# A change to a kernel

A Trainium2 kernel in raw Bass. Each change is traced through the code before it is run; then its result is given, and at the end why.

## The inputs

The reference program's inputs, by name, type and shape:

~~~text
x: float32 [256, 1024]
src: int32 [8192]
dst: int32 [8192]
L0_gnn_W_hh: float32 [2048, 1024]
L0_gnn_b_hh: float32 [1024]
L0_gnn_W_oo: float32 [2048, 1024]
L0_gnn_b_oo: float32 [1024]
L0_gnn_W_ho: float32 [2048, 1024]
L0_gnn_b_ho: float32 [1024]
L0_gnn_W_a: float32 [1024, 1]
L0_gnn_b_a: float32 [1]
L0_gnn_W_hn: float32 [2048, 1024]
L0_gnn_b_hn: float32 [1024]
L0_gnn_W_on: float32 [2048, 1024]
L0_gnn_b_on: float32 [1024]
L1_gnn_W: float32 [1024, 1024]
L1_gnn_a: float32 [1, 2048]
~~~

## The kernel

This version passes the check below. Parts that the changes do not touch are left out, as marked.

~~~python
from contextlib import ExitStack
import concourse.bass as bass
from concourse import mybir
P = 128
N = 256
D = 1024
E = 8192
NH = 64
E_HH, E_OO = 128, 640
E_ST = E_HH + E_OO
E_HO = E - E_ST
JH = E_HO // P
JS = JH // 2
JO = E_OO // P
Q = 64
# ... lines 16 to 21 left out
KC = D // P
NS = 4
NB = 4
SLOPE, EPS_L1, EPS_LN = 0.1, 1e-5, 1e-5
# ... lines 26 to 34 left out
def gnn_two_layers(nc, x, src, dst, W_hh, b_hh, W_oo, b_oo, W_ho, b_ho, W_a, b_a, W_hn, b_hn, W_on, b_on,
                   L1_W, L1_a, out):
    ctx = ExitStack()
    with ctx:
        def sb(name, shape, dt=F32, stack=ctx):
            return stack.enter_context(nc.sbuf_tensor(name, shape, dt))
        def sem(name):
            return ctx.enter_context(nc.semaphore(name))
        x_nat = sb("x_nat", [P, 2, D])
        xT_hi = sb("xT_hi", [P, KC, N], F32R)
        xT_lo = sb("xT_lo", [P, KC, N], F32R)
# ... lines 46 to 48 left out
        lo_in_raw = sb("lo_in_raw", [P, NS, 2, D], F32R)
        W_hi = sb("W_hi", [P, NB, D], F32R)
        W_lo = sb("W_lo", [P, NB, D], F32R)
        wa_bc = sb("wa_bc", [P, D])
        bias_bc = sb("bias_bc", [P, 2, D])
# ... lines 54 to 58 left out
        irow = sb("irow", [P, N + 1])
# ... lines 60 to 62 left out
        ones_f = sb("ones_f", [P, P])
# ... lines 64 to 75 left out
        oh_dist = sb("oh_dist", [P, 2, 2, 2 * P], BF16)
        oh = sb("oh", [P, 2, 2, 2 * P], F32R)
        before_ends = ExitStack()
        cum = sb("cum", [P, NC, JH], F32, before_ends)
        before_ends.close()
        sc = sb("sc", [P, U, 3, Q])
        junk = sb("junk", [P, D], BF16)
# ... lines 83 to 88 stand in the diff
        ba_bc = sb("ba_bc", [P, 1])
        before_sums = ExitStack()
        place_no = sb("place_no", [P, P, JS], BF16, before_sums)
        cle = sb("cle", [P, NT, NC], BF16, before_sums)
        before_sums.close()
        S_log = sb("S_log", [P, 3, 2, N])
        S_cnt = sb("S_cnt", [P, 3, 2, N])
# ... lines 96 to 111 left out
        hh_x = sb("hh_x", [P, 2, KC, P], F32, before_halves)
        before_halves.close()
        x_both = sb("x_both", [P, KC, 2, 2, Q], F32R, regions)
        before_hi_01 = ExitStack()
        st_oh = sb("st_oh", [P, 2, 1 + JO, N], BF16, before_hi_01)
        st_scr = sb("st_scr", [P, 2, 3, N], BF16, before_hi_01)
# ... lines 118 to 146 left out
        PT = sb("PT", [P, 2, N], F32, last)
# ... lines 148 to 150 left out
        x1 = sb("x1", [P, 2, D], F32, last)
        h1 = sb("h1", [P, 2, D], F32, last)
        y1 = sb("y1", [P, 2, D], F32, last)
        y2 = sb("y2", [P, 2, D], F32, last)
# ... lines 155 to 159 left out
        hi_apart = [hi_01[:, 0, :], hi_01[:, 1, :], hi_2[:], hi_3[:]]
# ... lines 161 to 163 left out
        ps = ctx.enter_context(nc.psum_tensor("ps", [P, 4096], F32))
        G0, G1 = ps[:, 0:2048], ps[:, 2048:4096]
# ... lines 166 to 169 left out
        def bank(b):
            return ps[:, b * 512:(b + 1) * 512]
# ... lines 172 to 183 left out
        biases_in = sem("biases_in")
        w_in = [sem(f"w_in{i}") for i in range(NS)]
# ... lines 186 to 188 left out
        chunk_used = sem("chunk_used")
        pool_done = sem("pool_done")
        dve_done = sem("dve_done")
        setup_done = sem("setup_done")
        pe_step = sem("pe_step")
        act_step = sem("act_step")
        dve_step = sem("dve_step")
# ... lines 196 to 202 left out
        gathered = sem("gathered")
        reduced = sem("reduced")
        ends_made = sem("ends_made")
        scaled = sem("scaled")
        quarter_hi = sem("quarter_hi")
        scattered = sem("scattered")
        counted = sem("counted")
# ... lines 210 to 215 stand in the diff
        for k in range(0, KC, 2):
            stream += [("ho", W_ho, k), ("hh", W_hh, k)]
        stream += [("hh", W_hh, k) for k in range(KC, 2 * KC, 2)]
        stream += [("ho", W_ho, k) for k in range(KC, 2 * KC, 2)]
        update_order = [("hn", 0), ("on", 0), ("hn", 2), ("on", 2), ("hn", 4), ("on", 4), ("hn", 6), ("hn", 8), ("on", 6),
                        ("hn", 10), ("on", 8), ("hn", 12), ("on", 10), ("hn", 14), ("on", 12), ("on", 14)]
        stream += [(name, W_hn if name == "hn" else W_on, k) for name, k in update_order]
        stream += [("l1", L1_W, k) for k in range(0, KC, 2)]
        chunks = [(name, k + i) for name, _, k in stream for i in range(2)]
        END = {"ooA": 8, "ooB": 16, "hoA": 30, "hh": 40, "hoB": 48, "hn": 76, "upd": 80, "h1": 88}
        UX = END["hoB"] + 2 * NB
        def by_pool(n):
# ... lines 228 to 235 stand in the diff
            return [m for m in range(n + 1) if split(m) and not apart(m)]
# ... lines 237 to 256 stand in the diff
            return ACT_STAGES.index(s) + 1
        def dve_at(s):
            return DVE_STAGES.index(s) + 1
        block = ctx.enter_context(nc.Block())
        @block.sync
        def _(sp):
            def x_half(k):
                own = slice(k * D // 2, (k + 1) * D // 2)
                sp.dma_start(x_nat[:, :, own], x[:, own].rearrange("(h p) d -> p h d", p=P)).then_inc(x_in[k], 16)
            x_half(0)
            for n, (name, W, k) in enumerate(stream):
                if n >= NS:
                    last_of = 2 * (n - NS) + 1
                    if not split(last_of) or apart(last_of):
                        sp.wait_ge(chunk_used, last_of + 1)
                    else:
                        sp.wait_ge(lo_made, lo_count(last_of, False))
                    if lo_count(last_of, True):
                        sp.wait_ge(lo_pool, lo_count(last_of, True))
                sp.dma_start(W_raw[:, n % NS, :, :], W[k * P:(k + 2) * P, :].rearrange("(i p) d -> p i d", p=P)) \
                  .then_inc(w_in[n % NS], 16)
                if n == 0:
                    x_half(1)
                if n == NS - 1:
                    sp.dma_start(bias_bc[:, 1, :], b_oo.partition_broadcast(P)).then_inc(biases_in, 16)
                    sp.dma_start(wa_bc[:], W_a.rearrange("d o -> (d o)").partition_broadcast(P)).then_inc(consts_in, 16)
                    sp.dma_start(ba_bc[:], b_a.partition_broadcast(P)).then_inc(consts_in, 16)
                    for to, b in ((bias_bc[:, 0, :], b_hh), (b_ho_bc[:], b_ho)):
                        sp.dma_start(to, b.partition_broadcast(P)).then_inc(biases_in, 16)
# ... lines 286 to 292 stand in the diff
            mine = [0]
            def link(ins):
                mine[0] += 1
                ins.then_inc(pool_done, 1)
                pool.wait_ge(pool_done, mine[0])
            ga = nc.gpsimd
            exact = dict(allow_small_or_imprecise_dtypes=True)
            ga.memset(eps_ln[:], EPS_LN).then_inc(eps_made, 1)
            link(ga.memset(ident[:], 0.0))
            ga.affine_select(out=ident[:], in_=ident[:], compare_op=ALU.not_equal, fill=1.0, base=0, pattern=[[-1, P]],
                             channel_multiplier=1).then_inc(ident_made, 1)
            ga.iota(irow[:], pattern=[[1, N + 1]], base=0, channel_multiplier=0, **exact).then_inc(pool_done, 1)
            ga.memset(gate[:], 1.0).then_inc(pool_done, 1)
            ga.memset(tri[:], 1.0).then_inc(pool_done, 1)
            ga.memset(ones_b[:], 1.0).then_inc(pool_done, 1)
            ga.memset(ones_f[:], 1.0).then_inc(pool_done, 1)
            ga.memset(zero_b[:], 0.0).then_inc(pool_done, 1)
            pool.wait_ge(pool_done, 7)
            mine[0] = 7
            link(ga.affine_select(out=tri[:], in_=tri[:], compare_op=ALU.is_gt, fill=0.0, base=0,
                                  pattern=[[1, P]], channel_multiplier=-1))
            link(ga.memset(gate[:, :, 0:1], 0.0))
            for q in range(2):
                link(ga.iota(pcol[q * Q:(q + 1) * Q, 0:1], pattern=[[0, 1]], base=1, channel_multiplier=1, **exact))
            link(ga.tensor_scalar(pcol[:, 1:2], pcol[:, 0:1], -1.0, None, ALU.mult))
            ga.nop().then_inc(setup_done, 1)
# ... lines 319 to 322 left out
            def lows(a, b):
                for n in range(a, b):
                    if by_pool(n):
                        pool.wait_ge(hi_made, hi_count(n))
                        hi, lo = halves(n)
                        ga.tensor_tensor(lo, W_raw[:, n // 2 % NS, n % 2, :], hi.bitcast(F32), ALU.subtract) \
                          .then_inc(lo_pool, 1)
# ... lines 330 to 332 left out
            def add_targets(t):
                pool.wait_ge(sources_in[t - 1], 16)
                pool.indirect_dma_start(row_of(t), None, tab_dram[1], bass.IndirectOffsetOnAxis(st_col[:, 1, t:t + 1], 0),
                                        compute_op=ALU.add).then_inc(rows_in[t - 1], 16)
# ... lines 337 to 342 left out
            def ends(t):
# ... lines 344 to 346 left out
                link(ga.tensor_tensor(pair, irow[:, 1:Q + 1].unsqueeze(1).unsqueeze(1).broadcast_to([P, 2, 2, Q]),
                                      keys[:, t:t + 2, 0:2].unsqueeze(3).broadcast_to([P, 2, 2, Q]), ALU.subtract))
                ga.tensor_scalar(pair, pair, 0.0, None, ALU.is_equal).then_inc(ends_made, 1)
            pool.wait_ge(dve_step, dve_at("key_u8"))
            pool.dma_start(key_dram.rearrange("k t m -> t k m"), key_u8[:]).then_inc(keys_out, 16)
            pool.wait_ge(keys_out, 16)
            for a, b in ((0, 2), (2, NT)):
                if a:
                    pool.wait_ge(chunk_used, END["hh"])
# ... lines 356 to 358 left out
            for q in range(2):
                for i, part in enumerate((xT_hi, xT_lo) if q == 0 else (xT_lo, xT_hi)):
                    ga.tensor_copy(x_both[:, :, q, i, :], part[:, :, q * Q:(q + 1) * Q]).then_inc(both_made, 1)
            for t in range(0, NT, 2):
                ends(t)
                if t % 8 == 0 and 8 <= t <= 64:
                    lows(END["hoB"] + t // 8 - 1, END["hoB"] + t // 8)
            pool.wait_ge(gathered, NT)
            link(ga.memset(pick_f[:], 0.0))
# ... lines 368 to 373 stand in the diff
        def _(act):
            sa = nc.scalar
            for k, v in enumerate((src, dst)):
                act.dma_start(edges[:, k, :], v[E_ST:E].rearrange("(p j) -> p j", p=P)).then_inc(edges_in, 16)
            for k, v in enumerate((src, dst)):
                act.dma_start(st_col[:, k, 0:1], v[0:E_HH].rearrange("(p j) -> p j", p=P)).then_inc(indices_in, 16)
                act.dma_start(st_col[:, k, 1:], v[E_HH:E_ST].rearrange("(p j) -> p j", p=P)).then_inc(indices_in, 16)
            act.wait_ge(eps_made, 1)
            sa.copy(warm[:, 0:1], eps_ln[:])
            def high(n):
                act.wait_ge(w_in[n // 2 % NS], 16 * (n // 2 // NS + 1))
                if len(in_ring(n)) > NB and not apart(n):
                    act.wait_ge(chunk_used, in_ring(n)[-1 - NB] + 1)
                sa.copy(halves(n)[0], W_raw[:, n // 2 % NS, n % 2, :]).then_inc(hi_made, 1)
            def highs(a, b):
                for n in range(a + NB, min(b + NB, len(chunks))):
                    high(n)
            def x_high(k):
                act.wait_ge(pe_step, pe_at(f"xT{k}"))
                sa.copy(flat(xT_hi, 4 * k, 4 * k + 4), G0[:, k * D:(k + 1) * D]).then_inc(act_step, 1)
            def places(k):
                own = slice(k * Q, (k + 1) * Q)
                sa.copy(place_no[:, own, :], irow[:, own].unsqueeze(2).broadcast_to([P, Q, JS])).then_inc(places_made, 1)
            def static_distances(a, b):
                for t in range(a, b):
                    for k in range(2):
                        sa.activation(st_oh[:, k, t, :], irow[:, 0:N], ACT.Abs, bias=st_colf[:, k, t:t + 1], scale=-1.0) \
                          .then_inc(st_dist_made, 1)
            def static_onehots(k):
                act.wait_ge(st_dist_made, 2 * (1 + JO))
                sa.activation(st_oh[:, k, :, :], st_oh[:, k, :, :], ACT.Relu, bias=1.0, scale=-1.0).then_inc(st_oh_made, 1)
# ... lines 405 to 416 left out
            act.wait_ge(pe_step, pe_at("x_rowsT"))
            sa.copy(hh_x[:].rearrange("p k c n -> p (k c n)"), G0).then_inc(act_step, 1)
            high(10)
            high(11)
            act.wait_ge(dve_step, dve_at("ooA_out"))
# ... lines 422 to 434 left out
            act.wait_ge(chunk_used, END["ooB"])
            sa.copy(tabs[:, 1, :, :].rearrange("p h d -> p (h d)"), G0).then_inc(act_step, 1)
            act.wait_ge(act_step, act_at("ooB_out"))
# ... lines 438 to 440 left out
            def take(T, kind, b):
                sa.copy(T[:, kind, :, :].rearrange("p h n -> p (h n)"), bank(b)).then_inc(act_step, 1)
# ... lines 443 to 451 left out
            act.wait_ge(dve_step, dve_at("hoA_b"))
# ... lines 453 to 463 left out
            for k in range(2):
                act.dma_start(bias_bc[:, k, :], L1_a[0, k * D:(k + 1) * D].partition_broadcast(P)) \
                   .then_inc(biases_in, 16)
            act.wait_ge(pe_step, pe_at("hoB_0"))
            table_high(B_tab, G1, 0, 2)
            act.wait_ge(pe_step, pe_at("hoB_1"))
            table_high(B_tab, G1, 2, 4, 0, D // 2)
            act.wait_ge(chunk_used, END["hoB"])
            table_high(B_tab, G1, 2, 4, D // 2, D // 2)
            def distance(j):
                sa.activation(oh_dist[:, j % 2, :, :], key_rows[:, :, 2 * j * P:2 * (j + 1) * P], ACT.Abs,
                              bias=pcol[:, 1:2]).then_inc(dist_made, 1)
# ... lines 476 to 491 left out
            for j in range(1, NT // 2):
# ... lines 493 to 495 left out
                if j % 4 == 2 and END["hoB"] + j // 4 < UX:
                    high(END["hoB"] + j // 4)
# ... lines 498 to 503 left out
            for k, b in enumerate((b_hn, b_on)):
                act.dma_start(bn_rows[:, k, :], b.partition_broadcast(Q)).then_inc(biases_in, 16)
            act.wait_ge(scattered, 1 + JO + NT)
            for q in range(2):
                ins = sa.copy(S_cnt[q * Q:(q + 1) * Q, 2, :, :],
                              G0[0:Q, 0:D].rearrange("p (h q n) -> p q h n", h=2, n=N)[:, q, :, :])
            ins.then_inc(act_step, 1)
            act.wait_ge(pick_made, 1)
            sa.copy(pick[:], pick_f[:])
            act.wait_ge(biases_in, 112)
            sa.copy(bn_parts[:], bn_rows).then_inc(act_step, 1)
            high(UX)
            high(UX + 1)
            act.wait_ge(dve_step, dve_at("maxima"))
            for h in range(2):
                sa.activation(S_log[:, :, h, :], S_log[:, :, h, :], ACT.Exp, bias=small[:, h:h + 1]) \
                    .then_inc(act_step, 1)
            high(UX + 2)
            high(UX + 3)
            for s in range(2):
                act.wait_ge(pe_step, pe_at(f"zT{s}"))
                sa.copy(flat(zT_hi, 4 * s, 4 * s + 4), G0[:, 0:D]).then_inc(act_step, 1)
                act.wait_ge(act_step, act_at(f"zT{s}"))
                for q in range(2):
                    ins = sa.copy(z_both[:, 4 * s:4 * s + 4, q, q, :],
# ... lines 529 to 595 stand in the diff
            mine = [0]
            def link(ins):
                mine[0] += 1
                ins.then_inc(dve_done, 1)
                dve.wait_ge(dve_done, mine[0])
            said = [0]
            def stage(name):
                assert DVE_STAGES[said[0]] == name, name
                said[0] += 1
                v.nop().then_inc(dve_step, 1)
            def low(n):
                if not by_pool(n):
                    dve.wait_ge(hi_made, hi_count(n))
                    hi, lo = halves(n)
                    v.tensor_tensor(lo, W_raw[:, n // 2 % NS, n % 2, :], hi.bitcast(F32), ALU.subtract).then_inc(lo_made, 1)
            def lows(a, b):
                for n in range(a, b):
                    low(n)
            def x_low(k):
                own = (4 * k, 4 * k + 4)
                dve.wait_ge(act_step, act_at(f"xT{k}"))
                link(v.tensor_tensor(flat(xT_lo, *own), G0[:, k * D:(k + 1) * D], flat(xT_hi, *own).bitcast(F32),
                                     ALU.subtract))
# ... lines 619 to 623 left out
            def tile_values(s, k):
                cols = slice(s * JS, (s + 1) * JS)
                link(v.tensor_tensor(tile_val[:, :, k, :], tile_oh[:],
                                     val[:, k, cols].unsqueeze(2).broadcast_to([P, JS, NT]), ALU.mult))
# ... lines 628 to 653 left out
            dve.wait_ge(pe_step, pe_at("totals"))
# ... lines 655 to 680 left out
            dve.wait_ge(chunk_used, END["ooA"])
            dve.wait_ge(biases_in, 48)
# ... lines 683 to 710 left out
            dve.wait_ge(pe_step, pe_at("perm0"))
# ... lines 712 to 716 left out
            def oo_logit(t):
                dve.wait_ge(rows_in[t - 1], 16)
                link(v.scalar_tensor_tensor(junk[:], row_of(t), 0.0, wa_bc[:], ALU.max, ALU.mult,
                                            accum_out=st_logit[:, t:t + 1]))
            def hh_logit():
                acc = G0[:, 0:D]
                dve.wait_ge(chunk_used, END["hh"])
                link(v.tensor_tensor(acc, acc, bias_bc[:, 0, :], ALU.add))
                link(v.scalar_tensor_tensor(junk[:], acc, 0.0, wa_bc[:], ALU.max, ALU.mult,
                                            accum_out=st_logit[:, 0:1]))
# ... lines 727 to 733 left out
            def static_operands(t, nth):
                if nth >= 2:
                    dve.wait_ge(scattered, nth - 1)
# ... lines 737 to 767 left out
            dve.wait_ge(pe_step, pe_at("perm1"))
# ... lines 769 to 771 left out
            dve.wait_ge(pe_step, pe_at("keysT"))
# ... lines 773 to 776 left out
            dve.wait_ge(act_step, act_at("C_hh"))
# ... lines 778 to 781 left out
            dve.wait_ge(chunk_used, END["hoA"])
# ... lines 783 to 790 left out
            dve.wait_ge(act_step, act_at("C_oo"))
# ... lines 792 to 802 left out
            for kind, sums in ((1, "L_oo"), (0, "L_hh")):
                dve.wait_ge(act_step, act_at(sums))
# ... lines 805 to 812 left out
            def reduce_tile(t):
                acc = ps[:, (1 + t % NG) * D:(2 + t % NG) * D]
                dve.wait_ge(gathered, t + 1)
                v.scalar_tensor_tensor(acc, acc, 0.0, wa_bc[:], ALU.max, ALU.mult,
                                       accum_out=keys[:, t, 2:3]).then_inc(reduced, 1)
# ... lines 818 to 823 left out
            dve.wait_ge(act_step, act_at("counts"))
            mean_logits(2)
            link(v.tensor_reduce(small[:, 2:4], S_log[:, 2, :, :], AX, ALU.max))
            link(v.tensor_tensor(small[:, 2:4], small[:, 2:4], small[:, 44:46], ALU.max))
            link(v.tensor_scalar(small[:, 0:2], small[:, 2:4], -1.0, None, ALU.mult))
            stage("maxima")
            for h in range(2):
                dve.wait_ge(act_step, act_at(f"soft{h}"))
                link(v.tensor_tensor(S_log[:, :, h, :], S_log[:, :, h, :], S_cnt[:, :, h, :], ALU.mult))
                link(v.tensor_tensor(S_log[:, 0, h, :], S_log[:, 0, h, :], S_log[:, 1, h, :], ALU.add))
                link(v.scalar_tensor_tensor(S_log[:, 0, h, :], S_log[:, 0, h, :], 1.0, S_log[:, 2, h, :],
                                            ALU.mult, ALU.add, accum_out=small[:, 4 + h:5 + h]))
            link(v.tensor_scalar(small[:, 6:8], small[:, 4:6], 0.0, None, ALU.is_equal))
            link(v.tensor_tensor(small[:, 4:6], small[:, 4:6], small[:, 6:8], ALU.add))
            link(v.reciprocal(small[:, 6:8], small[:, 4:6]))
            for h in range(2):
                link(v.tensor_scalar(S_log[:, 0, h, :], S_log[:, 0, h, :], small[:, 6 + h:7 + h], None, ALU.mult))
            stage("P")
            dve.wait_ge(pe_step, pe_at("PT"))
            link(v.tensor_copy(PT[:].rearrange("p h n -> p (h n)"), bank(0)))
            stage("PT")
            lows(UX, UX + NB)
            dve.wait_ge(act_step, act_at("parts"))
            link(v.tensor_tensor(bn_parts[Q // 2:Q], bn_rows[Q // 2:Q], bn_parts[Q // 2:Q].bitcast(F32), ALU.subtract))
            stage("parts")
            for s in range(2):
                dve.wait_ge(act_step, act_at(f"zT{s}"))
                own = (4 * s, 4 * s + 4)
                link(v.tensor_tensor(flat(zT_lo, *own), G0[:, 0:D], flat(zT_hi, *own).bitcast(F32), ALU.subtract))
                for q in range(2):
                    of = (slice(None), slice(*own), slice(q * Q, (q + 1) * Q))
                    link(v.tensor_copy(z_both[:, slice(*own), q, 1 - q, :], zT_lo[of]))
                dve.wait_ge(act_step, act_at(f"both{s}"))
                stage(f"zT{s}")
# ... lines 858 to 864 stand in the diff
                                            accum_out=y_sums[rows_of, 0:1]))
# ... lines 866 to 917 stand in the diff
                link(v.tensor_tensor(dots[:, 1, k:k + 1], dot_parts[:, 0, k:k + 1], dot_parts[:, 1, k:k + 1], ALU.add))
# ... lines 919 to 936 stand in the diff
            def elu_and_add(h, a, b, exp, relu, total):
                own = slice(a, b)
                dve.wait_ge(act_step, act_at(exp))
                link(v.scalar_tensor_tensor(y2[:, h, own], y2[:, h, own], 1.0, x1[:, h, own], ALU.min, ALU.add))
                dve.wait_ge(act_step, act_at(relu))
                link(v.scalar_tensor_tensor(y1[:, h, own], y1[:, h, own], small[:, 6 + h:7 + h], y2[:, h, own],
                                            ALU.mult, ALU.add, accum_out=total))
            dve.wait_ge(x1_less_one, 1)
            elu_and_add(0, 0, D, "h_exp0", "h_relu0", y_sums[:, 0:1])
            mean(0, "mean2")
            elu_and_add(1, 0, 512, "h_exp1", "h_relu1", y_sums[:, 2:3])
# ... lines 948 to 960 stand in the diff
            mm = nc.tensor.matmul
            said = [0]
            def stage(ins, name):
                assert PE_STAGES[said[0]] == name, name
                said[0] += 1
                ins.then_inc(pe_step, 1)
# ... lines 967 to 969 left out
            def dense(a, b, acc, hi, lo, blocks, first, end):
                for n in range(a, b):
                    W1, W0 = split_chunk(n)
                    for m in range(blocks):
                        for x_part, W_parts in ((hi, (W1, W0)), (lo, (W1,))):
                            for f in range(0, D, 512):
                                for W in W_parts:
                                    ins = mm(acc[:, m * D + f:m * D + f + 512], x_part(n - first, m), W[:, f:f + 512],
                                             start=(n == first and x_part is hi and W is W1),
                                             stop=(n == end - 1 and x_part is lo))
                    ins.then_inc(chunk_used, 1)
            def x_dense(a, b, acc, first=None, end=None):
                dense(a, b, acc, lambda c, m: xT_hi[:, c, m * P:(m + 1) * P],
                      lambda c, m: xT_lo[:, c, m * P:(m + 1) * P], 2, a if first is None else first,
                      b if end is None else end)
            def last_of_hoB():
                for m, columns in ((0, (0, 512)), (1, (0,)), (1, (512,))):
                    for n in range(END["hh"] + NB, END["hoB"]):
                        W1, W0 = split_chunk(n)
                        c = n - END["hh"]
                        for part, Ws in ((xT_hi, (W1, W0)), (xT_lo, (W1,))):
# ... lines 991 to 994 left out
                        if columns == (512,):
                            ins.then_inc(chunk_used, 1)
# ... lines 997 to 1007 left out
            def hh_dense(a, b):
                for n in range(a, b):
                    row = chunks[n][1]
                    pe.wait_ge(w_in[n // 2 % NS], 16 * (n // 2 // NS + 1))
# ... lines 1012 to 1014 left out
                    ins.then_inc(chunk_used, 1)
# ... lines 1016 to 1018 left out
            def perm(s):
                pe.wait_ge(dve_step, dve_at(f"placed{s}"))
# ... lines 1021 to 1030 left out
            def scatter_static(t, nth):
                logits = bank(0 if t == 0 else 2)
                pe.wait_ge(st_made, nth + 1)
# ... lines 1034 to 1041 left out
            pe.wait_ge(dve_step, dve_at("xT0"))
            x_dense(0, 3, G1, 0, END["ooA"])
            pe.wait_ge(setup_done, 1)
            pe.wait_ge(dve_step, dve_at("tot"))
# ... lines 1046 to 1049 left out
            pe.wait_ge(dve_step, dve_at("totals"))
# ... lines 1051 to 1056 left out
            pe.wait_ge(act_step, act_at("hh_x"))
            x_dense(END["ooA"], END["ooB"], G0)
            pe.wait_ge(dve_step, dve_at("ooA_out"))
            hoA_dense(16, 18)
            pe.wait_ge(act_step, act_at("ooB_out"))
# ... lines 1062 to 1066 left out
            pe.wait_ge(dve_step, dve_at("keys"))
# ... lines 1068 to 1073 left out
            pe.wait_ge(dve_step, dve_at("key_u8"))
# ... lines 1075 to 1078 left out
            pe.wait_ge(dve_step, dve_at("hoA_lo"))
            hoB = (G1, END["hh"], END["hoB"])
            x_dense(END["hh"], END["hh"] + 1, *hoB)
            pe.wait_ge(act_step, act_at("C_hh"))
# ... lines 1083 to 1092 left out
            pe.wait_ge(act_step, act_at("L_hh"))
# ... lines 1094 to 1116 left out
            for t in range(NT):
                of_source, of_target, column, _ = load(t)
                if t == 0:
                    pe.wait_ge(dve_step, dve_at("hoB_lo"))
# ... lines 1121 to 1123 left out
            def update(a, b, parts=(0, 1)):
                for n in range(a, b):
# ... lines 1126 to 1146 left out
                    if 1 in parts:
                        ins.then_inc(chunk_used, 1)
            pe.wait_ge(both_made, 4)
            pe.wait_ge(reduced, NT - (NT - 1) % NG)
            update(END["hoB"], END["hoB"] + 2)
            for t in range(NT - LAG, NT):
                scatter(t, load(t + LAG)[2])
            update(END["hoB"] + 2, UX)
            pe.wait_ge(dve_step, dve_at("P"))
            for hs in range(2):
                for hd in range(2):
                    ins = nc.tensor.transpose(bank(0)[:, hs * N + hd * P:hs * N + (hd + 1) * P],
                                              S_log[:, 0, hd, hs * P:(hs + 1) * P], ident[:])
            stage(ins, "PT")
            pe.wait_ge(dve_step, dve_at("PT"))
            for s in range(2):
                if s == 1:
                    pe.wait_ge(dve_step, dve_at("zT0"))
                for c in range(4):
                    for hs in range(2):
                        d = 4 * s + c
                        ins = mm(G0[:, c * N:(c + 1) * N], x_nat[:, hs, d * P:(d + 1) * P], PT[:, hs, :],
                                 start=(hs == 0), stop=(hs == 1))
                stage(ins, f"zT{s}")
                update(UX + 2 * s, UX + 2 * s + 2)
                if s == 1:
                    pe.wait_ge(dve_step, dve_at("parts"))
                    for acc, k, columns in ((G0[:, D:2 * D], 0, slice(Q, Q + P)), (G1[:, 0:D], 1, slice(Q, Q + P)),
                                            (G1[:, D:2 * D], 1, slice(0, P))):
                        for f in range(0, D, 512):
                            mm(acc[:, f:f + 512], pick[:, columns], bn_parts[:, k, f:f + 512], start=False, stop=False,
                               skip_group_check=True)
            update(UX + 4, 70)
            pe.wait_ge(dve_step, dve_at("zT1"))
# ... lines 1181 to 1192 stand in the diff
                for part, Ws in ((xT_hi, (W1, W0)), (xT_lo, (W1,))):
                    for f in columns:
                        for W in Ws:
# ... lines 1196 to 1217 stand in the diff
            def hp(hs, n, hd):
                return mm(G1[:, hs * D + n * 512:hs * D + (n + 1) * 512], PT[:, hd, hs * P:(hs + 1) * P],
# ... lines 1220 to 1234 stand in the diff
                stage(ins, f"hp{1 + n}")
_INS = ['x', 'src', 'dst', 'L0_gnn_W_hh', 'L0_gnn_b_hh', 'L0_gnn_W_oo', 'L0_gnn_b_oo', 'L0_gnn_W_ho', 'L0_gnn_b_ho',
        'L0_gnn_W_a', 'L0_gnn_b_a', 'L0_gnn_W_hn', 'L0_gnn_b_hn', 'L0_gnn_W_on', 'L0_gnn_b_on', 'L1_gnn_W', 'L1_gnn_a']
def kernel(**inputs):
    import numpy as _np
    import concourse.bacc as _bacc
    from concourse import mybir as _mybir
# ... lines 1242 to 1248 left out
    args.append(nc.dram_tensor("out_0_dram", (N, D), F32, kind="ExternalOutput").ap())
# ... lines 1250 to 1252 left out
~~~

## The check

Each version is built for the chip and then run in the instruction-level simulator with its race detector on. The run must end, and the outputs must be finite and agree with the reference within bounds. A version can fail by a data race, a semaphore race, a deadlock, NaN or inf, wrong values, a read of memory that it has not written, or a refusal by the build. The simulator fills memory that was never written with NaN and refuses most reads of bytes that still belong to an earlier tile.

## Change 1, to the kernel above

~~~diff
--- before.py
+++ after.py
@@ -83,6 +83,7 @@
         small = sb("small", [P, 64])
         dots, dot_parts = (small[:, k:k + 4].rearrange("p (h k) -> p h k", h=2) for k in (34, 38))
         y_sums, less_mean, squares, rstd = (small[:, k:k + 4] for k in (46, 50, 54, 58))
+        slopes = small[:, 14:16]
         eps_ln = sb("eps_ln", [P, 1])
         warm = sb("warm", [P, 2])
         deviations = sb("deviations", [P, 2])
@@ -210,6 +211,7 @@
         both_made = sem("both_made")
         pick_made = sem("pick_made")
         x1_less_one = sem("x1_less_one")
+        less_target = sem("less_target")
         squared = sem("squared")
         out_in = sem("out_in")
         stream = [("oo", W_oo, k) for k in range(0, 2 * KC, 2)]
@@ -228,8 +230,10 @@
             return END["hoB"] <= n < UX
         def split(n):
             return chunks[n][0] != "hh"
+        def late(n):
+            return n >= END["upd"]
         def apart(n):
-            return END["hoB"] + NB <= n < UX
+            return END["hoB"] + NB <= n < UX or END["upd"] <= n < END["upd"] + 2
         def hi_count(n):
             return sum(split(m) for m in range(n + 1))
         def in_ring(n):
@@ -237,20 +241,23 @@
         def ring(n):
             return (len(in_ring(n)) - 1) % NB
         def halves(n):
+            in_place = lo_in_raw[:, n // 2 % NS, n % 2, :]
+            if late(n):
+                return (hi_apart[2 + n - END["upd"]] if apart(n) else W_hi[:, ring(n), :]), in_place
             if apart(n):
-                return hi_apart[n - END["hoB"] - NB], lo_in_raw[:, n // 2 % NS, n % 2, :]
+                return hi_apart[n - END["hoB"] - NB], in_place
             return W_hi[:, ring(n), :], W_lo[:, ring(n), :]
         def lo_count(n, pool):
             return sum(split(m) and by_pool(m) == pool for m in range(n + 1))
         PE_STAGES = ["xT0", "xT1", "totals", "x_rowsT", "perm0", "perm1", "keysT", "hoB_0", "hoB_1", "PT", "zT0", "zT1", "q1",
-                     "x1T0", "x1T1", "h_0", "h_1", "albc", "hp0", "sums", "hp1", "hp2"]
+                     "x1T0a", "x1T0b", "x1T1", "h_0", "h_1", "albc", "sums", "hp0", "hp1", "hp2"]
         ACT_STAGES = ["xT0", "xT1", "hh_x", "ooB_out", "C_hh", "C_oo", "L_oo", "L_hh", "counts", "parts", "soft0", "soft1", "zT0", "both0", "zT1",
-                      "both1", "q0_low", "q1_low", "sd0", "x1T0", "sd1", "x1T1", "h1_0", "h1_1",
-                      "exp0", "exp1", "h_relu0", "h_exp0", "h_exp1", "h_relu1", "h_exp2", "h_relu2", "sd2", "sd3", "out3"]
+                      "both1", "q0_low", "q1_low", "sd0", "x1T0a", "sd1", "x1T0b", "x1T1", "h1_0", "h1_1a",
+                      "exp0", "exp1", "h1_1", "h_exp0", "h_relu0", "h_exp1", "h_relu1", "h_exp2", "h_relu2", "sd2"]
         DVE_STAGES = ["xT0", "xT1", "tot", "totals", "columns", "ooA_out", "placed0", "placed1", "keys", "key_u8", "hoA_b",
                       "hoA_lo", "hoB_lo", "maxima", "P", "PT", "parts", "zT0",
-                      "zT1", "mean0", "x1_0", "mean1", "x1T0", "x1_1", "x1T1", "dots0", "al", "dots1", "lr0", "lr1", "ET0", "ET1",
-                      "row_sums", "mean2", "mean3", "out0", "scale3", "out1"]
+                      "zT1", "mean0", "x1_0a", "mean1", "x1T0a", "x1_0b", "x1_1", "x1T0b", "x1T1", "dots0", "dots1a", "al", "dots1",
+                      "ET0", "ET1", "row_sums", "mean2", "mean3", "square2", "out0", "out1"]
         def pe_at(s):
             return PE_STAGES.index(s) + 1
         def act_at(s):
@@ -286,7 +293,7 @@
             sp.wait_ge(dve_step, dve_at("out0"))
             sp.dma_start(out[0:P, :], y2[:, 0, :]).then_inc(out_in, 16)
             sp.wait_ge(dve_step, dve_at("out1"))
-            sp.dma_start(out[P:N, 0:512], y2[:, 1, 0:512]).then_inc(out_in, 16)
+            sp.dma_start(out[P:P + Q, :], y2[0:Q, 1, :]).then_inc(out_in, 16)
             sp.wait_ge(out_in, 48)
         @block.gpsimd
         def _(pool):
@@ -368,6 +375,8 @@
             for r in (0, Q // 2):
                 link(ga.memset(pick_f[r:r + 1, 0:P], 1.0))
             ga.nop().then_inc(pick_made, 1)
+            pool.wait_ge(biases_in, 112)
+            ga.tensor_scalar(bias_bc[:, 1, :], bias_bc[:, 1, :], -1.0, None, ALU.mult).then_inc(less_target, 1)
             pool.wait_ge(pe_step, pe_at("x1T1"))
             ga.tensor_scalar(x1[:], x1[:], -1.0, None, ALU.add).then_inc(x1_less_one, 1)
         @block.scalar
@@ -529,67 +538,76 @@
                                   zT_hi[:, 4 * s:4 * s + 4, q * Q:(q + 1) * Q])
                 ins.then_inc(act_step, 1)
                 highs(UX + 2 * s, UX + 2 * s + 2)
-            highs(UX + 4, END["hn"])
+            highs(UX + 4, END["upd"] + 2 - NB)
             def deviation(h, waste):
                 sa.activation(waste, y1[:, h, :], ACT.Square, bias=less_mean[:, h:h + 1], accum_out=squares[:, h:h + 1]) \
                     .then_inc(squared, 1)
-            def root(h, nth):
+            def root(a, b, nth):
                 act.wait_ge(squared, nth)
-                sa.activation(deviations[:, h:h + 1], squares[:, h:h + 1], ACT.Sqrt, bias=eps_ln[:, 0:1], scale=1.0 / D) \
+                sa.activation(deviations[:, a:b], squares[:, a:b], ACT.Sqrt, bias=eps_ln[:, 0:1], scale=1.0 / D) \
                     .then_inc(act_step, 1)
             def warm_up(func, to):
                 sa.activation(warm[:, to:to + 1], eps_ln[:, 0:1], func)
-            def x1_high(h):
-                act.wait_ge(pe_step, pe_at(f"x1T{h}"))
-                sa.copy(xT_hi[:, :, h * P:(h + 1) * P], G0[:, h * D:(h + 1) * D].rearrange("p (c n) -> p c n", n=P)) \
-                    .then_inc(act_step, 1)
+            def x1_high(h, a, b, stage_of):
+                act.wait_ge(pe_step, pe_at(stage_of))
+                sa.copy(xT_hi[:, a:b, h * P:(h + 1) * P],
+                        G0[:, h * D + a * P:h * D + b * P].rearrange("p (c n) -> p c n", n=P)).then_inc(act_step, 1)
             warm_up(ACT.Sqrt, 0)
             act.wait_ge(chunk_used, END["hn"])
             sa.copy(y2[0:Q, 0, :], G0[Q:P, D:2 * D]).then_inc(act_step, 1)
             act.wait_ge(pe_step, pe_at("q1"))
             sa.copy(y2[Q:P, 0, :], G1[0:Q, 0:D]).then_inc(act_step, 1)
-            highs(END["hn"], END["hn"] + 2)
+            high(END["upd"] + 2)
+            high(END["upd"] + 3)
             act.wait_ge(dve_step, dve_at("mean0"))
             deviation(0, x1[:, 0, :])
-            root(0, 1)
-            highs(END["hn"] + 2, END["upd"])
-            x1_high(0)
+            root(0, 1, 1)
+            high(END["upd"] + 4)
+            x1_high(0, 0, KC // 2, "x1T0a")
             act.wait_ge(dve_step, dve_at("mean1"))
             deviation(1, x1[:, 1, :])
-            root(1, 2)
-            x1_high(1)
-            highs(END["upd"], END["h1"])
+            root(1, 2, 2)
+            high(END["upd"] + 5)
+            x1_high(0, KC // 2, KC, "x1T0b")
+            x1_high(1, 0, KC, "x1T1")
+            high(END["upd"] + 6)
+            high(END["upd"] + 7)
             warm_up(ACT.Exp, 1)
-            for h in range(2):
-                act.wait_ge(dve_step, dve_at(f"dots{h}"))
-                sa.copy(h1[:, h, :], G1[:, h * D:(h + 1) * D]).then_inc(act_step, 1)
-            for h in range(2):
-                act.wait_ge(dve_step, dve_at(f"lr{h}"))
-                sa.activation(PT[:, h, :], PT[:, h, :], ACT.Exp, scale=-1.0).then_inc(act_step, 1)
+            def h_copy(h, a, b):
+                sa.copy(h1[:, h, a:b], G1[:, h * D + a:h * D + b]).then_inc(act_step, 1)
+            def powers(h):
+                sa.activation(PT[:, h, :], G0[:, 0:N], ACT.Exp, bias=dots[:, h, 1:2], scale=-1.0)
+                sa.activation(y2[:, 1, h * N:(h + 1) * N], G0[:, 0:N], ACT.Exp, bias=slopes[:, h:h + 1], scale=-SLOPE) \
+                    .then_inc(act_step, 1)
+            act.wait_ge(dve_step, dve_at("dots0"))
+            h_copy(0, 0, D)
+            act.wait_ge(dve_step, dve_at("dots1a"))
+            h_copy(1, 0, 512)
+            act.wait_ge(pe_step, pe_at("albc"))
+            powers(0)
+            act.wait_ge(dve_step, dve_at("dots1"))
+            powers(1)
+            h_copy(1, 512, D)
             def positive(h, a, b):
                 sa.activation(y1[:, h, a:b], G1[:, h * D + a:h * D + b], ACT.Relu).then_inc(act_step, 1)
             def exponential(h, a, b):
                 sa.activation(y2[:, h, a:b], G1[:, h * D + a:h * D + b], ACT.Exp, scale=small[:, 6 + h:7 + h]) \
                     .then_inc(act_step, 1)
             act.wait_ge(pe_step, pe_at("hp0"))
-            positive(0, 0, D)
             act.wait_ge(dve_step, dve_at("row_sums"))
             exponential(0, 0, D)
+            positive(0, 0, D)
             for part, (a, b) in ((1, (0, 512)), (2, (512, D))):
                 act.wait_ge(pe_step, pe_at(f"hp{part}"))
                 exponential(1, a, b)
                 positive(1, a, b)
-            act.wait_ge(dve_step, dve_at("mean2"))
-            deviation(0, h1[:, 0, :])
-            root(0, 3)
+            warm_up(ACT.Sqrt, 0)
             act.wait_ge(dve_step, dve_at("mean3"))
             deviation(1, h1[:, 1, :])
-            root(1, 4)
-            act.wait_ge(dve_step, dve_at("scale3"))
-            sa.activation(y2[:, 1, 512:D], y1[:, 1, 512:D], ACT.Identity, bias=small[:, 10:11], scale=rstd[:, 1:2]) \
-                .then_inc(act_step, 1)
-            act.wait_ge(act_step, act_at("out3"))
-            act.dma_start(out[P:N, 512:D], y2[:, 1, 512:D]).then_inc(out_in, 16)
+            act.wait_ge(dve_step, dve_at("square2"))
+            root(0, 2, 3)
+            act.wait_ge(dve_step, dve_at("out1"))
+            act.dma_start(out[P + Q:N, :], y2[Q:P, 1, :]).then_inc(out_in, 16)
         @block.vector
         def _(dve):
             v = nc.vector
@@ -858,7 +876,7 @@
                 lows(UX + NB + 2 * s, UX + NB + 2 * s + 2)
             link(v.tensor_tensor(S_cnt[:, 0, :, :], S_cnt[:, 0, :, :], S_cnt[:, 1, :, :], ALU.add))
             link(v.tensor_tensor(S_cnt[:, 0, :, :], S_cnt[:, 0, :, :], S_cnt[:, 2, :, :], ALU.add))
-            lows(UX + NB + 4, END["upd"])
+            lows(UX + NB + 4, END["upd"] + 2)
             def merge(acc, part, rows_of):
                 link(v.tensor_tensor(acc, acc, part, ALU.add))
                 link(v.scalar_tensor_tensor(y1[rows_of, 0, :], acc, 0.0, x_nat[rows_of, 0, :], ALU.max, ALU.add,
@@ -866,52 +884,59 @@
             def mean(h, name):
                 link(v.tensor_scalar(less_mean[:, h:h + 1], y_sums[:, h:h + 1], -1.0 / D, None, ALU.mult))
                 stage(name)
-            def inverse(h, deviation):
-                dve.wait_ge(act_step, act_at(deviation))
-                link(v.reciprocal(rstd[:, h:h + 1], deviations[:, h:h + 1]))
+            def inverse(a, b, name):
+                dve.wait_ge(act_step, act_at(name))
+                link(v.reciprocal(rstd[:, a:b], deviations[:, a:b]))
             def normalise(dest, part, h):
                 link(v.tensor_scalar(dest, part, less_mean[:, h:h + 1], rstd[:, h:h + 1], ALU.add, ALU.mult))
-            def x1_low(h):
-                dve.wait_ge(act_step, act_at(f"x1T{h}"))
+            def x1_low(h, a, b, name):
+                dve.wait_ge(act_step, act_at(name))
                 own = slice(h * P, (h + 1) * P)
-                link(v.tensor_tensor(xT_lo[:, :, own], G0[:, h * D:(h + 1) * D].rearrange("p (c n) -> p c n", n=P),
-                                     xT_hi[:, :, own].bitcast(F32), ALU.subtract))
-                stage(f"x1T{h}")
+                link(v.tensor_tensor(xT_lo[:, a:b, own],
+                                     G0[:, h * D + a * P:h * D + b * P].rearrange("p (c n) -> p c n", n=P),
+                                     xT_hi[:, a:b, own].bitcast(F32), ALU.subtract))
+                stage(name)
             dve.wait_ge(act_step, act_at("q0_low"))
             merge(G0[0:Q, D:2 * D], y2[0:Q, 0, :], slice(0, Q))
             dve.wait_ge(act_step, act_at("q1_low"))
             merge(G1[Q:P, 0:D], y2[Q:P, 0, :], slice(Q, P))
             mean(0, "mean0")
-            low(END["upd"])
-            inverse(0, "sd0")
-            normalise(x1[:, 0, :], y1[:, 0, :], 0)
-            stage("x1_0")
+            low(END["upd"] + 2)
+            inverse(0, 1, "sd0")
+            normalise(x1[:, 0, 0:512], y1[:, 0, 0:512], 0)
+            stage("x1_0a")
             dve.wait_ge(chunk_used, END["upd"])
             link(v.scalar_tensor_tensor(y1[:, 1, :], G1[:, D:2 * D], 0.0, x_nat[:, 1, :], ALU.max, ALU.add,
                                         accum_out=y_sums[:, 1:2]))
             mean(1, "mean1")
-            low(END["upd"] + 1)
-            x1_low(0)
-            inverse(1, "sd1")
+            x1_low(0, 0, KC // 2, "x1T0a")
+            low(END["upd"] + 3)
+            normalise(x1[:, 0, 512:D], y1[:, 0, 512:D], 0)
+            stage("x1_0b")
+            inverse(1, 2, "sd1")
             normalise(x1[:, 1, :], y1[:, 1, :], 1)
             stage("x1_1")
-            lows(END["upd"] + 2, END["upd"] + NB)
-            x1_low(1)
-            lows(END["upd"] + NB, END["h1"])
+            low(END["upd"] + 4)
+            x1_low(0, KC // 2, KC, "x1T0b")
+            low(END["upd"] + 5)
+            x1_low(1, 0, KC, "x1T1")
+            lows(END["upd"] + 6, END["h1"])
             def dot(h, k, a, b, total):
                 link(v.scalar_tensor_tensor(y1[:, h, a:b], G1[:, h * D + a:h * D + b], 1.0, bias_bc[:, k, a:b],
                                             ALU.mult, ALU.mult, accum_out=total))
             def source_dots(h):
                 link(v.tensor_scalar(y2[:, 0, h * P:(h + 1) * P], ident[:], dots[:, h, 0:1], None, ALU.mult))
-            dve.wait_ge(biases_in, 80)
+            dve.wait_ge(less_target, 1)
             dve.wait_ge(pe_step, pe_at("h_0"))
             for k in range(2):
                 dot(0, k, 0, D, dots[:, 0, k:k + 1])
+            link(v.tensor_scalar(slopes[:, 0:1], dots[:, 0, 1:2], SLOPE, None, ALU.mult))
             stage("dots0")
             source_dots(0)
             dve.wait_ge(pe_step, pe_at("h_1"))
             for k in range(2):
                 dot(1, k, 0, 512, dot_parts[:, 0, k:k + 1])
+            stage("dots1a")
             dve.wait_ge(chunk_used, END["h1"])
             for k in range(2):
                 dot(1, k, 512, D, dot_parts[:, 1, k:k + 1])
@@ -919,18 +944,15 @@
                 if k == 0:
                     source_dots(1)
                     stage("al")
+            link(v.tensor_scalar(slopes[:, 1:2], dots[:, 1, 1:2], SLOPE, None, ALU.mult))
             stage("dots1")
-            dve.wait_ge(pe_step, pe_at("albc"))
-            for h in range(2):
-                link(v.tensor_scalar(PT[:, h, :], G0[:, 0:N], dots[:, h, 1:2], None, ALU.add))
-                link(v.scalar_tensor_tensor(PT[:, h, :], PT[:, h, :], SLOPE, PT[:, h, :], ALU.mult, ALU.max))
-                stage(f"lr{h}")
             for h in range(2):
                 dve.wait_ge(act_step, act_at(f"exp{h}"))
+                link(v.tensor_tensor(PT[:, h, :], PT[:, h, :], y2[:, 1, h * N:(h + 1) * N], ALU.min))
                 link(v.tensor_tensor(PT[:, h, :], PT[:, h, :], S_cnt[:, 0, h, :], ALU.mult))
                 stage(f"ET{h}")
             dve.wait_ge(pe_step, pe_at("sums"))
-            link(v.tensor_scalar(small[:, 4:6], G0[:, 512:1024].rearrange("p (h n) -> p h n", h=2)[:, :, 0],
+            link(v.tensor_scalar(small[:, 4:6], G0[:, 512:512 + 2 * 512].rearrange("p (h n) -> p h n", h=2)[:, :, 0],
                                  EPS_L1, None, ALU.add))
             link(v.reciprocal(small[:, 6:8], small[:, 4:6]))
             stage("row_sums")
@@ -948,13 +970,13 @@
             elu_and_add(1, 512, D, "h_exp2", "h_relu2", y_sums[:, 3:4])
             link(v.tensor_tensor(y_sums[:, 1:2], y_sums[:, 2:3], y_sums[:, 3:4], ALU.add))
             mean(1, "mean3")
-            inverse(0, "sd2")
+            link(v.scalar_tensor_tensor(h1[:, 0, :], y1[:, 0, :], less_mean[:, 0:1], y1[:, 0, :], ALU.add, ALU.mult,
+                                        accum_out=squares[:, 0:1]))
+            stage("square2")
+            inverse(0, 2, "sd2")
             normalise(y2[:, 0, :], y1[:, 0, :], 0)
             stage("out0")
-            inverse(1, "sd3")
-            link(v.tensor_scalar(small[:, 10:11], less_mean[:, 1:2], rstd[:, 1:2], None, ALU.mult))
-            stage("scale3")
-            normalise(y2[:, 1, 0:512], y1[:, 1, 0:512], 1)
+            normalise(y2[:, 1, :], y1[:, 1, :], 1)
             stage("out1")
         @block.tensor
         def _(pe):
@@ -1181,12 +1203,12 @@
             update(70, END["hn"])
             update(END["hn"], END["upd"], (0,))
             update(END["hn"], END["upd"], (1,))
-            def transpose_x1(h):
-                pe.wait_ge(dve_step, dve_at(f"x1_{h}"))
-                for c in range(KC):
+            def transpose_x1(h, a, b, ready, name):
+                pe.wait_ge(dve_step, dve_at(ready))
+                for c in range(a, b):
                     ins = nc.tensor.transpose(G0[:, h * D + c * P:h * D + (c + 1) * P], x1[:, h, c * P:(c + 1) * P],
                                               ident[:])
-                stage(ins, f"x1T{h}")
+                stage(ins, name)
             def h_chunk(n, m, columns):
                 W1, W0 = split_chunk(n)
                 c = n - END["upd"]
@@ -1196,22 +1218,27 @@
                             ins = mm(G1[:, m * D + f:m * D + f + 512], part[:, c, m * P:(m + 1) * P], W[:, f:f + 512],
                                      start=(c == 0 and part is xT_hi and W is W1), stop=(c == KC - 1 and part is xT_lo))
                 return ins
-            transpose_x1(0)
-            pe.wait_ge(dve_step, dve_at("x1T0"))
-            for n in range(END["upd"], END["upd"] + NB):
+            both = END["upd"] + 6
+            transpose_x1(0, 0, KC // 2, "x1_0a", "x1T0a")
+            pe.wait_ge(dve_step, dve_at("x1T0a"))
+            for n in range(END["upd"], both):
+                if n == END["upd"] + KC // 2:
+                    pe.wait_ge(dve_step, dve_at("x1T0b"))
                 h_chunk(n, 0, (0, 512))
                 if n == END["upd"] + 1:
-                    transpose_x1(1)
+                    transpose_x1(0, KC // 2, KC, "x1_0b", "x1T0b")
+                if n == END["upd"] + 2:
+                    transpose_x1(1, 0, KC, "x1_1", "x1T1")
             pe.wait_ge(dve_step, dve_at("x1T1"))
-            for n in range(END["upd"], END["upd"] + NB):
+            for n in range(END["upd"], both):
                 h_chunk(n, 1, (0, 512)).then_inc(chunk_used, 1)
-            for n in range(END["upd"] + NB, END["h1"]):
+            for n in range(both, END["h1"]):
                 ins = h_chunk(n, 0, (0, 512))
             stage(ins, "h_0")
-            for n in range(END["upd"] + NB, END["h1"]):
+            for n in range(both, END["h1"]):
                 ins = h_chunk(n, 1, (0,))
             stage(ins, "h_1")
-            for n in range(END["upd"] + NB, END["h1"]):
+            for n in range(both, END["h1"]):
                 h_chunk(n, 1, (512,)).then_inc(chunk_used, 1)
             pe.wait_ge(dve_step, dve_at("al"))
             stage(mm(G0[:, 0:N], ones_f[:], y2[:, 0, 0:N], start=True, stop=True), "albc")
@@ -1220,15 +1247,16 @@
                           h1[:, hd, n * 512:(n + 1) * 512], start=(hd == 0), stop=(hd == 1))
             for hd in range(2):
                 pe.wait_ge(dve_step, dve_at(f"ET{hd}"))
-                pe.wait_ge(act_step, act_at("h1_1"))
+                for hs in range(2):
+                    ins = mm(bank(1 + hs)[:, 0:1], PT[:, hd, hs * P:(hs + 1) * P], ones_f[:, 0:1],
+                             start=(hd == 0), stop=(hd == 1))
+                if hd == 1:
+                    stage(ins, "sums")
                 for n in range(2):
+                    if hd and n:
+                        pe.wait_ge(act_step, act_at("h1_1"))
                     ins = hp(0, n, hd)
             stage(ins, "hp0")
-            for hs in range(2):
-                for hd in range(2):
-                    ins = mm(G0[:, 512 + hs * N:512 + hs * N + 1], PT[:, hd, hs * P:(hs + 1) * P], ones_f[:, 0:1],
-                             start=(hd == 0), stop=(hd == 1))
-            stage(ins, "sums")
             for n in range(2):
                 for hd in range(2):
                     ins = hp(1, n, hd)
~~~

### Trace

1. Hunks in order.
 - `slopes = small[:, 14:16]`, and a new semaphore `less_target`.
 - `late`, a wider `apart`, and `halves`: chunks 80 and 81 take `hi_2`/`hi_3`; chunks 80..87 put their low part into `lo_in_raw`.
 - Three stage lists re-cut.
 - SP stores rows 128..191 and ACT stores rows 192..255.
 - Pool negates `bias_bc[:, 1, :]`.
 - ACT: `highs` reaches 81, `x1_high` goes in parts, `powers` is new, the `h1_1` copy is split, one `root(0, 2, 3)`.
 - DVE: x1 normalised in parts, slopes, min of two exponentials, variance of half 0 on DVE.
 - PE: transposes in parts, six chunks before the ring tail, row sums in banks 1 and 2.

2. Numbers: `UX` = 48 + 8 = 56 and `END["upd"]` = 80. There are 88 chunks in 44 pairs. `highs(60, 78)` runs `high(64)`..`high(81)`; the later calls are 82, 83, 84, 85, 86, 87. That is ascending with no gap, so `hi_count` matches. DVE does lows 64..81, then 82, 83, 84, 85, 86 and 87, also ascending, so `lo_count` matches.

3. Can a reload overwrite an in-place low part? Chunks 80..87 are pairs 40..43 in slots 0..3, and no pair 44 exists. SP's last wait is for pair 43, with `last_of` = 79, neither late nor apart, so its existing wait on `lo_made` stands. Each low waits on `hi_made`, hence on ACT's read of the raw chunk, before overwriting it.

4. Is the earlier content of `hi_2` and `hi_3` dead when `high(80)` writes? They held chunks 54 and 55. `high(80)` skips the ring wait, but `high(79)` ahead of it on ACT waits for `in_ring(79)[-5] + 1` = 76 on `chunk_used`. Chunks 54 and 55 are consumed by then. Where `hi_2` and `hi_3` sit against `x1`, `y1`, `PT` is in left-out lines; that stays open.

5. Ring `W_hi`: `in_ring(82)` ends 76, 77, 78, 79, 82, so 82 waits for 77. Likewise 83 waits for 78, 84 for 79, 85 for 80. Then 86 waits for 83 and 87 for 84. PE's `h_chunk(n, 1, ...)` over 80..85 raises the count to 86 without needing chunk 86; the tail takes it to 88 = `END["h1"]`.

6. Is there a cycle around the split transposes? DVE posts `mean0`, takes low 82 (ACT did `high(82)` before waiting on `mean0`), waits for `sd0` and posts `x1_0a`. PE posts `x1T0a`. ACT does `high(84)`, then the first x1 copy. DVE posts `mean1` before waiting for that copy, then posts `x1T0a`. PE runs chunks 80 and 81 and waits for `x1_0b`, which DVE posts after low 83. ACT's `sd1` needs only `mean1`. DVE posts `x1_1`, and PE transposes half 1 after chunk 82. PE waits for `x1T0b` before chunk 84; DVE needs ACT's second copy, which follows `high(85)` (count 80, already reached). DVE takes low 85 before the half 1 low, matching ACT's order. Every wait points at something already enabled.

7. Stage lists. PE posts x1T0a, x1T0b, x1T1, h_0, h_1, albc, sums, hp0, hp1, hp2. DVE posts x1_1, x1T0b, x1T1, dots0, dots1a, al, dots1, ET0, ET1, row_sums, mean2, mean3, square2, out0, out1. ACT increments h1_0, h1_1a, exp0, exp1, h1_1, then exp before relu three times, then sd2. All three agree with their lists.

8. Sign and formula: `biases_in` totals 48 + 32 + 32 = 112, so Pool's wait covers every DMA. Pool posts `pick_made` before it, and ACT issues the `bn_rows` DMAs before waiting on that, so Pool does not block ACT. `dots[:, h, 1]` becomes -t. The first exponential is exp(-s - t), the second exp(-0.1(s + t)). Their minimum equals exp(-max(x, 0.1x)), the old value. DVE's replacement wait on `less_target` also covers `bias_bc[:, 0, :]` through Pool's wait.

9. Does `powers` read ready data? Bank 0 is guarded by `albc`; `slopes[:, 0:1]` precedes `dots0` and `slopes[:, 1:2]` precedes `dots1`. Its scratch `y2[:, 1, 0:512]` does not meet `source_dots`, which uses `y2[:, 0, 0:256]`. `exponential(1, 0, 512)` overwrites the scratch only after `hp1`, behind `ET1`, which follows DVE's reads. Other uses of `small[:, 14:16]` in left-out lines cannot be seen.

10. PSUM sharing: the Trainium skill's PSUM page says two engines on one bank and quadrant collide, and a starting matmul clears bits over its whole bank.
 - ACT's first `h1` copy reads banks 4 and 5 after `dots0`. `h_copy(1, 0, 512)` reads bank 6 after `dots1a`, while DVE goes on with bank 7. Bank 7 is copied after `dots1`.
 - The two open row-sum groups sit in banks 1 and 2, and the hp groups in 4 and 5, so no start clears another group's bits. The strided read of `G0[:, 512:1536]` picks columns 512 and 1024, the starts of those banks.

11. The old `h1_1` wait ahead of every hp matmul is gone. Can `hp(0, n, 0)` overwrite banks 4 and 5 too early? PE waits for `ET0`, DVE posts that after `exp0`, and `exp0` counts behind `h1_0` and `h1_1a` on ACT. For hd = 1, n = 0 reads `h1[:, 1, 0:512]`, covered by `h1_1a`; n = 1 has the explicit `h1_1` wait, which also covers `hp(1, ...)` writing bank 7.

12. Variance of half 0: the sum of (y - m)·y equals the sum of (y - m)² because the deviations sum to zero. The junk goes to `h1[:, 0, :]` after `h_exp2`, hence after `hp2`, so PE has finished with `h1`. `root(0, 2, 3)` waits for `square2` and for the third `squared` increment, made by `deviation(1, ...)`; the first two came from layer 0. Both columns of `squares` are ready.

13. Stores: `out0` and `out1` guard all reads of `y2`. Three DMAs add 48, and rows 0..127, 128..191, 192..255 cover the output.

14. Weighing: the riskiest new access that can be followed is PE's hp write into banks 4 and 5 without the old wait, closed by `dve.wait_ge(act_step, act_at(f"exp{h}"))` ahead of `ET0`. No printed line yields a fault. What remains is the placement of `hi_2`/`hi_3` and other uses of `small[:, 14:16]` in unseen lines. The forecast is a pass.

Verdict before the run: it passes the check (chance of passing: 79 in 100).

### Result

The version passed the check. It also gave the right result on a Trainium2 chip.

## Why change 1 passed

A near version failed with a data race:

~~~text
PsumBankConflict: PSUM bank conflict (core 0): Activation READ(ps) and the earlier DVE READ(ps) both use PSUM bank 4, partitions 0-31, and nothing orders them: the earlier instruction is DVE instruction #295 and engine Activation is only synchronized with DVE instructions through #294.
[cut]
~~~

From that version to this one (the hunks that bear on the fault; 2 others are left out):

~~~diff
--- before.py
+++ after.py
@@ -253,9 +253,9 @@
                      "x1T0a", "x1T0b", "x1T1", "h_0", "h_1", "albc", "sums", "hp0", "hp1", "hp2"]
         ACT_STAGES = ["xT0", "xT1", "hh_x", "ooB_out", "C_hh", "C_oo", "L_oo", "L_hh", "counts", "parts", "soft0", "soft1", "zT0", "both0", "zT1",
-                      "both1", "q0_low", "q1_low", "sd0", "x1T0a", "sd1", "x1T0b", "x1T1", "h1_0", "h1_1a", "h1_1",
-                      "exp0", "exp1", "h_exp0", "h_relu0", "h_exp1", "h_relu1", "h_exp2", "h_relu2", "sd2"]
+                      "both1", "q0_low", "q1_low", "sd0", "x1T0a", "sd1", "x1T0b", "x1T1", "h1_0", "h1_1a",
+                      "exp0", "exp1", "h1_1", "h_exp0", "h_relu0", "h_exp1", "h_relu1", "h_exp2", "h_relu2", "sd2"]
         DVE_STAGES = ["xT0", "xT1", "tot", "totals", "columns", "ooA_out", "placed0", "placed1", "keys", "key_u8", "hoA_b",
                       "hoA_lo", "hoB_lo", "maxima", "P", "PT", "parts", "zT0",
-                      "zT1", "mean0", "x1_0a", "mean1", "x1T0a", "x1_0b", "x1_1", "x1T0b", "x1T1", "dots0", "al", "dots1",
+                      "zT1", "mean0", "x1_0a", "mean1", "x1T0a", "x1_0b", "x1_1", "x1T0b", "x1T1", "dots0", "dots1a", "al", "dots1",
                       "ET0", "ET1", "row_sums", "mean2", "mean3", "square2", "out0", "out1"]
         def pe_at(s):
@@ -580,14 +580,13 @@
                 sa.activation(y2[:, 1, h * N:(h + 1) * N], G0[:, 0:N], ACT.Exp, bias=slopes[:, h:h + 1], scale=-SLOPE) \
                     .then_inc(act_step, 1)
-            act.wait_ge(pe_step, pe_at("h_0"))
+            act.wait_ge(dve_step, dve_at("dots0"))
             h_copy(0, 0, D)
-            act.wait_ge(pe_step, pe_at("h_1"))
+            act.wait_ge(dve_step, dve_at("dots1a"))
             h_copy(1, 0, 512)
-            act.wait_ge(chunk_used, END["h1"])
-            h_copy(1, 512, D)
             act.wait_ge(pe_step, pe_at("albc"))
             powers(0)
             act.wait_ge(dve_step, dve_at("dots1"))
             powers(1)
+            h_copy(1, 512, D)
             def positive(h, a, b):
                 sa.activation(y1[:, h, a:b], G1[:, h * D + a:h * D + b], ACT.Relu).then_inc(act_step, 1)
@@ -938,4 +937,5 @@
             for k in range(2):
                 dot(1, k, 0, 512, dot_parts[:, 0, k:k + 1])
+            stage("dots1a")
             dve.wait_ge(chunk_used, END["h1"])
             for k in range(2):
~~~

The easiest place to break was the overlap of ACT's copies of banks 4 to 7 into `h1` with DVE's `dot` reads of the same banks. `act.wait_ge(dve_step, dve_at("dots0"))` holds back `h_copy(0, 0, D)`, which reads banks 4 and 5, until both half 0 dots are done. `stage("dots1a")` does this for bank 6, and the wait on `dots1`, which stands before `powers(1)`, does it for bank 7.

The near version had `act.wait_ge(pe_step, pe_at("h_0"))` there. That orders ACT after the matmuls, not after DVE's dots, which start on the same PE stage. The message names Activation READ and DVE READ of bank 4, partitions 0-31, with ACT synchronized only through #294. The pair is likely `h_copy(0, 0, D)` and the first `dot(0, k, 0, D, ...)` as #295. Its waits on `h_1` and on `chunk_used` left banks 6 and 7 open in the same way; no run shows those two (not run).

The rule comes from the message, and the Trainium skill's PSUM page agrees: two engines in one bank and quadrant collide, read against read included. The kernel before the change was protected by `act.wait_ge(dve_step, dve_at(f"dots{h}"))`.

The trace in hindsight. The forecast was right. Step 10 decided it: it placed the copy of banks 4 and 5 behind `dots0`, bank 6 behind `dots1a` and bank 7 behind `dots1`, which is the order that the near version lacked (it had the wait on `dots1`, but after the copy of bank 7). Step 14 ranked PE's hp write as riskiest, while the near version failed at the copies that step 10 had closed.

The ring waits 77, 78, 79, 80, 83 and 84, the 112 of `biases_in` and the three stage orders recount as written.

Steps 4 and 9 left open, on lines left out, the placement of `hi_2`/`hi_3` and other uses of `small[:, 14:16]`. The pass finds no fault there on the simulated run, and the chip gave the right result.

To carry over. When ACT and DVE both read a fresh PSUM result in one bank and quadrant, check that one is ordered after the other and not only after the matmul's stage: two such reads also conflict. When a copy is split to start sooner, check this for each bank.
